# A change to a kernel

A Trainium2 kernel in Tile. Each change is traced through the code before it is run; then its result is given, and at the end why.

## The inputs

From the reference program:

~~~python
kernel_name = 'mk_macaron_d4_jaxref_r8_22bfd1'
~~~

The reference program's inputs, by name, type and shape:

~~~text
L0_attn_x: float32 [4, 1024, 128]
L0_attn_qkv_w: float32 [128, 384]
L0_attn_qkv_b: float32 [384]
L0_attn_out_w: float32 [128, 128]
L0_attn_out_b: float32 [128]
L0_attn_g_attn: float32 [128]
L0_attn_b_attn: float32 [128]
L0_attn_g1: float32 [128]
L0_attn_b1: float32 [128]
L0_attn_g2: float32 [128]
L0_attn_b2: float32 [128]
L0_attn_w_ctx: float32 [128, 128]
L0_attn_w_x: float32 [128, 128]
L0_attn_b_inl: float32 [128]
L0_attn_ff_w1: float32 [128, 512]
L0_attn_ff_b1: float32 [512]
L0_attn_ff_w2: float32 [512, 128]
L0_attn_ff_b2: float32 [128]
L0_ffn_w_gate: float32 [352, 128]
L0_ffn_w_up: float32 [352, 128]
L0_ffn_w_down: float32 [128, 352]
L1_attn_W_qkv: float32 [128, 384]
L1_attn_b_qkv: float32 [384]
L1_attn_W_out: float32 [128, 128]
L1_attn_b_out: float32 [128]
L1_ffn_gate_w: float32 [8, 128]
L1_ffn_gate_up_proj: float32 [8, 1024, 128]
L1_ffn_down_proj: float32 [8, 128, 512]
L2_attn_W_qkv: float32 [128, 384]
L2_attn_W_out: float32 [128, 128]
L2_ffn_shared_w1: float32 [512, 128]
L2_ffn_shared_w2: float32 [128, 512]
L2_ffn_experts_w1: float32 [8, 512, 128]
L2_ffn_experts_w2: float32 [8, 128, 512]
L2_ffn_gate_w: float32 [8, 128]
L3_attn_Wq: float32 [128, 128]
L3_attn_Wk: float32 [128, 128]
L3_attn_Wv: float32 [128, 128]
L3_attn_Wo: float32 [128, 128]
L3_ffn_w1_w: float32 [512, 128]
L3_ffn_w1_s: float32 [512]
L3_ffn_w2_w: float32 [512, 128]
L3_ffn_w2_s: float32 [512]
L3_ffn_h1_w: float32 [512, 512]
L3_ffn_h1_s: float32 [512]
L3_ffn_h2_w: float32 [512, 512]
L3_ffn_h2_s: float32 [512]
L3_ffn_w3_w: float32 [128, 512]
L3_ffn_w3_s: float32 [128]
~~~

## The kernel

This version passes the check below. Parts that the changes do not touch are left out, as marked.

~~~python
import math
from collections import deque
from contextlib import ExitStack
import numpy as np
import concourse.bacc as bacc
import concourse.bass as bass
import concourse.tile as tile
from concourse import mybir
from concourse.bass_utils import run_bass_kernel_spmd
from concourse.masks import make_identity
F32 = mybir.dt.float32
I32 = mybir.dt.int32
BF16 = mybir.dt.bfloat16
AF = mybir.ActivationFunctionType
ALU = mybir.AluOpType
AX = mybir.AxisListType
PSUM = bass.MemoryType.PSUM
SYNC = mybir.DependencyInfo(mybir.DependencyClass.Sync, mybir.DependencyReason.DATA)
P = 128
B, S, D = 4, 1024, 128
H, HD = 16, 8
NG = 4
BLK = 512
TPB = BLK // P
NBLK = B * S // BLK
NT = S // P
I0 = 352
C0 = I0 // 4
FP4_BLOCK = 16
E = 8
FF = 512
NC = FF // P
HALF = NBLK // 2
TT = 256
RT = TT // P
NTT = (2 * HALF * BLK - E) // TT + E
WIDE = 3 * FF
CHUNK = 16
WHOLE = 1.5 * 2.0**23
STEP = 1.5 * 2.0**22
NUM_ITERS = 8
DT = 0.1
LN_EPS = 1e-5
MASKED = -(2.0**100)
VW = (H - 1) * (HD + 1) + 32
LEAD = 6
QKS = 3
ISQ = 1.0 / math.sqrt(HD)
ROPE_BASE = 500000.0
def _columns(v):
    return np.ascontiguousarray(v.reshape(-1, P).T)
def _softmax_attn_weights(q, k, v, out_w, bq, bk, bv, out_b):
    ws = [q.reshape(D, D), k.reshape(D, D), v.reshape(D, D), out_w]
    vecs = [_columns(b.reshape(-1)) for b in (bq, bk, out_b)]
    return np.concatenate(ws, 1), np.concatenate(vecs, 1), np.tile(bv.reshape(1, D), (P, 1))
# ... lines 56 to 68 left out
def _layout(a):
    o = {"x": a["L0_attn_x"].reshape(B * S, D)}
    o["l0f_gu"] = np.concatenate(
        [a[f"L0_ffn_{n}"].reshape(4, C0, D).transpose(1, 0, 2) for n in ("w_gate", "w_up")], 1
    )
    o["l0f_down"] = a["L0_ffn_w_down"]
    def heads(m):
        return m.reshape(D, 3, H, HD)
# ... lines 77 to 99 left out
    def down(w):
        return w.reshape(-1, D, NC, P).transpose(3, 0, 2, 1)
    o["gates"] = np.concatenate([a["L1_ffn_gate_w"].T, a["L2_ffn_gate_w"].T], 1)
    def experts(up, dn):
        rows = np.concatenate([up.transpose(0, 2, 1), down(dn).reshape(P, -1, FF).transpose(1, 0, 2)], 2)
        return rows.reshape(-1, rows.shape[-1])
# ... lines 106 to 111 left out
    def wide(w):
        return w.reshape(w.shape[0], NC, P).transpose(2, 1, 0).reshape(P, -1)
    o["l3f_w"] = np.concatenate(
        [
            a["L3_ffn_w1_w"].T,
            a["L3_ffn_w2_w"].T,
            wide(a["L3_ffn_h1_w"]),
            wide(a["L3_ffn_h2_w"]),
            wide(a["L3_ffn_w3_w"]),
        ],
        1,
    )
    o["l3f_s"] = np.concatenate(
        [_columns(a[f"L3_ffn_{n}_s"]) for n in ("w1", "w2", "h1", "h2", "w3")], 1
    )
    return {k: np.ascontiguousarray(v) for k, v in o.items()}
LAYERS = (
    "l0_ffn", "l0_attn", "l0_ffn", "l1_ffn", "l1_attn", "l1_ffn",
    "l2_ffn", "l2_attn", "l2_ffn", "l3_ffn", "l3_attn", "l3_ffn",
)
TOGETHER = (2, 2)
ORDER = (
    ((0,), 0), ((1,), 1), (("mixtures", 2, 3), 2), ((), (3, 0)), ((4,), (3, 1)), ((5,), 4), ((), (5, 0)),
    ((6,), (5, 1)), ((), (6, 0)), ((7, 8), (6, 1)), ((), (8, 0)), ((9,), (8, 1)), (("-mixtures", 10), 9), ((11,), 11),
)
LANES = ("fetch", "ends", "front", "alone", "linear", "ahead")
def finish(steps):
    for _ in steps:
        pass
def woven(streams, width, apart):
    streams, active, since = deque(streams), [], apart
    while streams or active:
        if streams and len(active) < width and (since >= apart or not active):
            active.append(streams.popleft())
            since = 0
        for s in list(active):
            if next(s, active) is active:
                active.remove(s)
        since += 1
        yield
class _Kernel:
    def __init__(self, ctx, tc, ins, out):
        self.tc, self.nc, self.ins, self.out = tc, tc.nc, ins, out
        self.const = ctx.enter_context(tc.tile_pool(name="const", bufs=1))
        self.small = ctx.enter_context(tc.tile_pool(name="small", bufs=4))
        self.mix = ctx.enter_context(tc.tile_pool(name="mix", bufs=2))
        self.memory = ctx.enter_context(tc.tile_pool(name="memory", bufs=1, space=bass.MemoryType.DRAM))
        self.version = [0] * NBLK
        self.lanes = {name: deque() for name in LANES}
        self.ps_big = ctx.enter_context(tc.tile_pool(name="ps_big", bufs=2, space=PSUM))
        self.ps_one = ctx.enter_context(tc.tile_pool(name="ps_one", bufs=4, space=PSUM))
# ... lines 163 to 170 left out
    def big(self):
        return self.ps_big.tile([P, 2, BLK], F32, tag="big", name="big")
    def one(self, name="one"):
        return self.ps_one.tile([P, BLK], F32, tag="one", name=name)
    def acc(self):
        return self.one("acc")
    def tr(self):
        return self.one("tr")
    def constants(self):
        nc, c = self.nc, self.const
        self.ident = c.tile([P, P], F32, name="ident")
        make_identity(nc, self.ident)
        self.mask_qk = c.tile([P, P], BF16, name="mask_qk")
        self.ident_b = c.tile([P, P], BF16, name="ident_b")
# ... lines 185 to 190 left out
        self.ones = c.tile([P, 1], F32, name="ones")
        nc.gpsimd.memset(self.ones, 1.0)
        self.below = c.tile([P, P], F32, name="below")
# ... lines 194 to 198 left out
        self.earlier = c.tile([P, P + E], F32, name="earlier")
        same, early = self.earlier[:, P:], self.earlier[:, :P].rearrange("p (t e) -> p t e", e=E)
# ... lines 201 to 206 left out
        self.less = c.tile([P, E, E], F32, name="less")
# ... lines 208 to 212 left out
        self.tile_at, self.expert_at, self.lane = (
            c.tile([P, n], F32, name=name) for n, name in ((NTT, "tile_at"), (E, "expert_at"), (1, "lane"))
# ... lines 215 to 220 left out
        self.heads = c.tile([P, P + H], F32, name="heads")
# ... lines 222 to 234 left out
        self.order = c.tile([P, E], F32, name="order")
# ... lines 236 to 239 left out
        self.neg_half = c.tile([P, TPB], F32, name="neg_half")
        nc.gpsimd.memset(self.neg_half, -0.5)
    def load(self, name, pool=None):
        src = self.ins[name]
        t = (pool or self.const).tile(list(src.shape), src.dtype, name=name, tag=name, bufs=1)
        self.nc.sync.dma_start(out=t, in_=src)
        return t
    def load_x(self):
        self.x = []
        for blk in range(NBLK):
            t = self.const.tile([P, TPB, D], F32, name=f"x{blk}", tag=f"x{blk}")
            self.nc.sync.dma_start(
                out=t,
                in_=self.ins["x"][blk * BLK : (blk + 1) * BLK, :].rearrange("(t p) d -> p t d", p=P),
            )
            self.x.append(t)
            if blk == 0:
                self.fp4_weights()
    def load_weights(self):
        for name in (
            "l0a_w", "l0a_bv", "l0a_v", "l0a_w2", "gates", "l1a_w", "l1a_bv", "l1a_v",
            "l2a_w", "rope", "l3a_w", "l3f_s",
        ):
            setattr(self, name, self.load(name))
    def clear_rows(self):
        n = 23
        with self.tc.tile_pool(name="clear", bufs=1, side="right", reuse_waits="tile") as pool:
            zero = pool.tile([P, n * D], F32, name="zero")
            self.nc.gpsimd.memset(zero, 0.0)
            for rows in self.rows_in:
                for at in range(0, NTT * TT, n * P):
                    m = min(n, NTT * TT // P - at // P)
                    self.nc.sync.dma_start(
                        out=rows[at : at + m * P, :].rearrange("(p k) d -> p (k d)", k=m), in_=zero[:, : m * D]
                    )
            self.nc.sync.dma_start(out=self.nothing[:, :], in_=zero[:4, :S])
    def layernorm(self, dst, src):
        nc = self.nc
        st = self.small.tile([P, TPB, 6], F32, tag="ln_st", name="ln_st")
        mv = self.small.tile([P, TPB, 2], F32, tag="ln_mv", name="ln_mv")
        ve = self.small.tile([P, TPB], F32, tag="ln_ve", name="ln_ve")
        rs = self.small.tile([P, TPB], F32, tag="ln_rs", name="ln_rs")
# ... lines 282 to 293 left out
    def transposed(self, tiles):
        ps = self.tr()
        for i, t in enumerate(tiles):
            n = t.shape[-1]
            self.nc.tensor.transpose(ps[:n, i * P : (i + 1) * P], t, self.ident)
        return ps
    def tick(self):
        for lane in self.lanes.values():
            while lane and next(lane[0], lane) is lane:
                lane.popleft()
    def beside(self, lane, task):
        self.lanes[lane].append(task)
    def need(self, blk, version):
        while self.version[blk] < version:
            yield
    def normed(self, pool, blk, version, dst):
        yield from self.need(blk, version)
        xn = pool.tile([P, TPB, D], F32, tag="xn", name="xn", bufs=2)
        yield from self.layernorm(xn, self.x[blk])
        ps = self.transposed([xn[:, i, :] for i in range(TPB)])
        self.nc.scalar.copy(dst, ps)
        yield
    def residual(self, blk, yT, base=None):
        ps = self.transposed([yT[:, bass.ts(i, P)] for i in range(TPB)])
        x = self.x[blk]
        self.nc.vector.tensor_tensor(
            x, ps.rearrange("p (t d) -> p t d", d=D), x if base is None else base, ALU.add
        )
        self.version[blk] += 1
        yield
    def opened(self, name, side, bufs=2):
        stack = ExitStack()
        pool = stack.enter_context(self.tc.tile_pool(name=name, bufs=bufs, side=side, reuse_waits="tile"))
        return pool, stack.close
    def fp4(self, pool, src, p, n):
        nc, v = self.nc, self.nc.vector
        nb = n // FP4_BLOCK
        def t(tag, shape=(P, n)):
            return pool.tile(list(shape), F32, tag=f"fp4_{tag}{n}", name=f"fp4_{tag}")[:p]
        def blocks(a):
            return a.rearrange("p (b k) -> p b k", k=FP4_BLOCK)
        def spread(a):
            return a.unsqueeze(2).to_broadcast([p, nb, FP4_BLOCK])
# ... lines 337 to 351 left out
    def fp4_weights(self):
        nc = self.nc
        self.wguT = self.const.tile([P, 2, I0], F32, name="wguT")
        self.wdT = self.const.tile([C0, 4, P], F32, name="wdT")
        with self.tc.tile_pool(name="fp4w", bufs=1) as pool:
            gu, dn = (self.load(n, pool) for n in ("l0f_gu", "l0f_down"))
            def gate_up():
                q = yield from self.fp4(pool, gu.rearrange("p c d -> p (c d)"), C0, 8 * D)
                for j in range(2):
                    ps = self.tr()
                    for c in range(4):
                        nc.tensor.transpose(
                            ps[:, c * C0 : (c + 1) * C0], q[:, bass.ts(4 * j + c, D)], self.ident[:C0, :C0]
                        )
                    nc.scalar.copy(self.wguT[:, j, :], ps[:, :I0])
            def down():
                q = yield from self.fp4(pool, dn, P, I0)
                ps = self.transposed([q[:, bass.ts(c, C0)] for c in range(4)])
                nc.scalar.copy(self.wdT.rearrange("p c d -> p (c d)"), ps[:C0, :])
            finish(woven([gate_up(), down()], 2, 0))
    def l0_ffn(self, k):
        pool, close = self.opened("l0f", "left")
        yield from woven((self.l0_block(pool, blk, k) for blk in range(NBLK)), 2, 12)
        close()
    def l0_block(self, pool, blk, k):
        nc = self.nc
        yield from self.need(blk, k)
        xn = pool.tile([P, TPB, D], F32, tag="xn", name="xn")
        yield from self.layernorm(xn, self.x[blk])
        xq = yield from self.fp4(pool, xn.rearrange("p t d -> p (t d)"), P, BLK)
        ps = self.transposed([xq[:, bass.ts(i, P)] for i in range(TPB)])
        xqT = pool.tile([P, BLK], F32, tag="xqT", name="xqT")
        nc.scalar.copy(xqT, ps)
        yield
        out = self.acc()
        for pair in range(TPB // 2):
            h = pool.tile([P, 2, I0], F32, tag="h", name="h")
            for i in range(2):
                tok = bass.ts(2 * pair + i, P)
                gu = self.big()
                for j in range(2):
                    nc.tensor.matmul(
                        gu[:, j, :I0], lhsT=xqT[:, tok], rhs=self.wguT[:, j, :], start=True, stop=True
                    )
                nc.scalar.activation(h[:, i, :], gu[:, 0, :I0], AF.Silu)
                nc.vector.tensor_tensor(h[:, i, :], h[:, i, :], gu[:, 1, :I0], ALU.mult)
                yield
            hq = yield from self.fp4(pool, h.rearrange("p i f -> p (i f)"), P, 2 * I0)
            hqTs = []
            for i in range(2):
                ps = self.transposed([hq[:, i * I0 + c * C0 : i * I0 + (c + 1) * C0] for c in range(4)])
                hqT = pool.tile([C0, 4, P], F32, tag="hqT", name="hqT", bufs=4)
                nc.scalar.copy(hqT.rearrange("p c t -> p (c t)"), ps[:C0, :])
                hqTs.append(hqT)
                yield
            for i in range(2):
                for c in range(4):
                    nc.tensor.matmul(
                        out[:, bass.ts(2 * pair + i, D)], lhsT=hqTs[i][:, c, :], rhs=self.wdT[:, c, :],
                        start=c == 0, stop=c == 3,
                    )
                yield
        x = self.x[blk].rearrange("p t d -> p (t d)")
        nc.vector.scalar_tensor_tensor(x, out, 0.5, x, ALU.mult, ALU.add)
        self.version[blk] += 1
        yield
    def attention_tiles(self, pool):
        self.qks = [pool.tile([P, 2, S], F32, tag=f"qk{k}", name=f"qk{k}", bufs=1) for k in range(QKS)]
        self.vas = [pool.tile([P, NT, VW], F32, tag=f"va{k}", name=f"va{k}", bufs=1) for k in range(2)]
        for t in self.qks:
            self.nc.vector.memset(t[:, 0], 0.0)
            self.nc.gpsimd.memset(t[:, 1], 1.0)
        for t in self.vas:
            self.nc.gpsimd.memset(t, 1.0)
    def values(self, va, xnT, wv, bv):
        nc = self.nc
        for t4 in range(0, NT, TPB):
            ps = self.acc()
            for i in range(TPB):
                nc.tensor.matmul(
                    ps[:, bass.ts(i, D)], lhsT=xnT[:, bass.ts(t4 + i, P)], rhs=wv, start=True, stop=True
                )
            for i in range(TPB):
                nc.vector.tensor_tensor(
                    va[:, t4 + i, : H * (HD + 1)].rearrange("p (h d) -> p h d", d=HD + 1)[:, :, :HD],
                    ps[:, bass.ts(i, D)].rearrange("p (h d) -> p h d", d=HD),
                    bv.rearrange("p (h d) -> p h d", d=HD),
                    ALU.add,
                )
            yield
    def dense(self, qd, xnT, w, vecs):
        nc = self.nc
        for half in range(S // BLK):
            cols = bass.ts(half, BLK)
            ps = self.big()
            for j in range(2):
                nc.tensor.matmul(ps[:, j, :], lhsT=w[:, bass.ts(j, D)], rhs=xnT[:, cols], start=True, stop=True)
            nc.scalar.activation(qd[:, 0, cols], ps[:, 0, :], AF.Identity, bias=vecs[:, 0:1])
            nc.vector.tensor_scalar(qd[:, 1, cols], ps[:, 1, :], vecs[:, 1:2], None, ALU.add)
            yield
    def laid_out(self, n, qd):
        for i in range(4):
            at = (n % NG * 4 + i) * HD
            self.nc.sync.dma_start(out=self.qks[n % QKS][32 * i : 32 * i + HD], in_=qd[at : at + HD])
        if n >= QKS:
            self.nc.sync.dma_start(out=self.qks[n % QKS][HD::32, 0], in_=self.nothing[:, :])
    def maxima(self, pool, n, qb, causal):
# ... lines 459 to 461 left out
        mx = pool.tile([P, 4, TPB], F32, tag="mx", name="mx", bufs=2)
        part = None if one else pool.tile([P, 2, 4, TPB], F32, tag="part", name="part", bufs=2)
        for t in range(TPB):
            q = qb * TPB + t
            keys = (q + 1) * P if causal else S
            for c in range(0, keys, BLK):
                w = min(keys - c, BLK)
                diag = causal and c + w == keys
                for pair in range(2):
                    ps = self.big()
                    for j in range(2):
                        rows = slice(32 * (2 * pair + j), 32 * (2 * pair + j + 1))
                        nc.tensor.matmul(
                            ps[:, j, :w], lhsT=qk[rows, 0, bass.ts(q, P)], rhs=qk[rows, 1, c : c + w],
                            start=True, stop=not diag,
                        )
                    if diag:
                        for j in range(2):
                            nc.tensor.matmul(
                                ps[:, j, w - P : w], lhsT=self.ident_b, rhs=self.mask_qk, start=False, stop=True
                            )
                    to = mx if one else part[:, c // BLK]
                    nc.vector.tensor_reduce(
                        to[:, 2 * pair : 2 * pair + 2, t], ps[:, :, :w], AX.X, ALU.max, negate=True
                    )
                    yield
        if not one:
            nc.vector.tensor_tensor(mx, part[:, 0], part[:, 1], ALU.min)
        ps = self.tr()
        m = 4 * TPB
        nc.tensor.transpose(ps[:m, :P], mx.rearrange("p i t -> p (i t)"), self.ident)
        rows = pool.tile([m, P], F32, tag="mrows", name="mrows", bufs=2)
        nc.vector.tensor_copy(rows, ps[:m, :P])
        by = self.memory.tile([4, BLK], F32, tag="mrows", name="mrows", bufs=4)
        nc.sync.dma_start(out=by.rearrange("i (t q) -> (i t) q", q=P), in_=rows)
        nc.sync.dma_start(out=qk[HD::32, 0, bass.ts(qb, BLK)], in_=by)
    def softmax_attention(self, pool, behind, w, vecs, bv, causal, begin, end):
        nc = self.nc
        wv = w[:, 2 * D : 3 * D]
        laid, at_group, ended, steps, done = 0, 0, 0, 0, {}
        ats, qds, ready = {}, {}, set()
        nqb = S // BLK
        def start(b):
            xnT = pool.tile([P, S], F32, tag="xnT", name="xnT", bufs=1)
            yield from begin(b, xnT)
            while laid < b * NG:
                yield
            qds[b] = pool.tile([P, 2, S], F32, tag="qd", name="qd", bufs=1)
            yield from self.dense(qds[b], xnT, w, vecs)
            ready.add(b)
            while ended < b - 1:
                yield
            yield from self.values(self.vas[b % 2], xnT, wv, bv)
            ready.add((b, "values"))
        def lay(n):
            nonlocal laid
            self.laid_out(n, qds[n // NG])
            laid = n + 1
        def all_maxima():
            nonlocal steps
            while 0 not in ready:
                yield
            lay(0)
            for n in range(B * NG):
                b, g = divmod(n, NG)
                if g == 1 and b + 1 < B:
                    self.beside("ahead", start(b + 1))
                if n + 1 < B * NG:
                    while (n + 1) // NG not in ready or at_group < n - 1:
                        yield
                    lay(n + 1)
                for qb in range(nqb):
                    for _ in self.maxima(pool, n, qb, causal):
                        steps += 1
                        yield
                    done[n, qb] = steps
        pending, tails = deque(), deque()
        def summed(n, kc, es, off, out, last):
            b, g = divmod(n, NG)
            def half(k):
                if kc == 0 and k == 0:
                    out.append(self.acc())
                lo, hi = max(off, k * BLK // 2), (k + 1) * BLK // 2
                if kc == 0:
                    lo, hi = off, BLK * (1 - k)
                for i in range(4 if lo < hi else 0):
                    nc.tensor.matmul(
                        out[0][32 * i : 32 * i + 32, lo:hi],
                        lhsT=self.vas[b % 2][:, kc, (4 * g + i) * (HD + 1) :][:, :32],
                        rhs=es[i][:, lo:hi], start=kc == 0, stop=last and k == 1,
                    )
            return [lambda k=k: half(k) for k in range(2)]
        def divided(n, qb, out):
            nonlocal ended
            b, g = divmod(n, NG)
            un = pool.tile([P, BLK], F32, tag="un", name="un", bufs=2)
# ... lines 558 to 561 left out
            rec = self.small.tile([P, 4 * TPB], F32, tag="rec", name="rec")
# ... lines 563 to 569 left out
            if g == NG - 1 and qb == nqb - 1:
                ended = b + 1
                self.beside("ends", end(b, ats.pop(b)))
            yield
        def along():
            if tails and next(tails[0], tails) is tails:
                tails.popleft()
            if pending:
                pending.popleft()()
            while pending and not callable(pending[0]):
                tails.append(pending.popleft())
        self.beside("ahead", start(0))
        yield
        maxima = all_maxima()
        for n in range(B * NG):
            b, g = divmod(n, NG)
            if g == 0:
                while (b, "values") not in ready:
                    next(maxima, None)
                    yield
                ats[b] = behind.tile([P, NT, D], F32, tag="at", name="at", bufs=2)
            for qb in range(nqb):
                while (n, qb) not in done or steps < done[n, qb] + LEAD:
                    if next(maxima, maxima) is maxima:
                        break
                    yield
                at_group, qk, out = n, self.qks[n % QKS], []
                nk = (qb + 1) * TPB if causal else NT
                for kc in range(nk):
                    diag = causal and kc >= qb * TPB
                    off = (kc - qb * TPB) * P if diag else 0
                    es = [None] * 4
                    for pair in (1, 0):
                        for i in (2 * pair, 2 * pair + 1):
# ... lines 604 to 609 left out
                            es[i] = pool.tile([P, BLK], F32, tag="es", name="es", bufs=10)
# ... lines 611 to 625 left out
    def projected(self, pool, at, half, w, bias=None):
        nc = self.nc
        ps = self.transposed([at[:, half * TPB + i, :] for i in range(TPB)])
        aT = pool.tile([P, BLK], F32, tag="aT", name="aT", bufs=1)
        nc.scalar.copy(aT, ps)
        yield
        ps = self.acc()
        nc.tensor.matmul(ps, lhsT=w, rhs=aT, start=True, stop=True)
        yT = pool.tile([P, BLK], F32, tag="yT", name="yT", bufs=2)
        if bias is None:
            nc.scalar.copy(yT, ps)
        else:
            nc.scalar.activation(yT, ps, AF.Identity, bias=bias)
        yield
        return yT
    def l1_attn(self, k):
        w, vecs = self.l1a_w, self.l1a_v
        pool, close = self.opened("l1a", "right")
        self.attention_tiles(pool)
        def begin(b, xnT):
            for half in range(2):
                yield from self.normed(pool, 2 * b + half, k, xnT[:, bass.ts(half, BLK)])
        def end(b, at):
            for half in range(2):
                yT = yield from self.projected(pool, at, half, w[:, -D:], vecs[:, 2:3])
                yield from self.residual(2 * b + half, yT)
            if b == B - 1:
                close()
        yield from self.softmax_attention(pool, pool, w, vecs, self.l1a_bv, False, begin, end)
    def l0_attn(self, k):
# ... lines 656 to 662 left out
        w_ctx, w_x, ff_w1, ff_w2 = w2[:, :D], w2[:, D : 2 * D], w2[:, 2 * D : 2 * D + FF], w2[:, 2 * D + FF :]
        behind, close_behind = self.opened("l0e", "right")
        pool, close = self.opened("l0a", "right")
        self.attention_tiles(pool)
        zs_of = {}
        def affine(pool, z, g, b, dst):
            zn = pool.tile([P, TPB, D], F32, tag="zn", name="zn", bufs=2)
            yield from self.layernorm(zn, z)
            ps = self.transposed([zn[:, i, :] for i in range(TPB)])
            nc.vector.tensor_scalar(dst, ps, g, b, ALU.mult, ALU.add)
            yield
        def begin(b, xnT):
            zs_of[b] = []
            for half in range(2):
                yield from self.need(2 * b + half, k)
                z = behind.tile([P, TPB, D], F32, tag="z", name="z", bufs=6)
                yield from self.layernorm(z, self.x[2 * b + half])
                yield from affine(pool, z, g_attn, b_attn, xnT[:, bass.ts(half, BLK)])
                zs_of[b].append(z)
        def end(b, at):
            zs = zs_of.pop(b)
            ctxs, xss = [], []
            for half in range(2):
# ... lines 686 to 691 left out
                xs = behind.tile([P, BLK], F32, tag="xs", name="xs", bufs=2)
# ... lines 693 to 695 left out
            for it in range(NUM_ITERS):
                for half in range(2):
                    xs, vs = xss[half], vss[half]
                    ps = self.acc()
                    nc.tensor.matmul(ps, lhsT=w_ctx, rhs=ctxs[half], start=True, stop=False)
                    nc.tensor.matmul(ps, lhsT=w_x, rhs=xs, start=False, stop=True)
                    u = behind.tile([P, BLK], F32, tag="u", name="u")
                    nc.scalar.activation(u, ps, AF.Tanh, bias=b_inl)
                    nc.vector.tensor_tensor(u, u, xs, ALU.subtract)
                    if vs is None:
                        vs = behind.tile([P, BLK], F32, tag="vs", name="vs")
                        nc.vector.tensor_scalar(vs, u, DT, None, ALU.mult)
                        vss[half] = vs
                    else:
                        nc.vector.tensor_tensor(u, u, vs, ALU.subtract)
                        nc.vector.scalar_tensor_tensor(vs, u, DT, vs, ALU.mult, ALU.add)
                    nc.vector.scalar_tensor_tensor(xs, vs, DT, xs, ALU.mult, ALU.add)
                    yield
            for half in range(2):
# ... lines 715 to 718 left out
                hT = behind.tile([P, BLK], F32, tag="hT", name="hT", bufs=1)
                yield from affine(behind, z, g2, b2, hT)
                nc.gpsimd.tensor_tensor(z, z, self.x[2 * b + half], ALU.add)
                gT = behind.tile([P, NC, BLK], F32, tag="gT", name="gT", bufs=1)
# ... lines 723 to 737 left out
                yT = behind.tile([P, BLK], F32, tag="yT", name="yT", bufs=2)
# ... lines 739 to 745 left out
    def router(self, pool, lg, n, from_logits, w1, w2):
        nc, v = self.nc, self.nc.vector
        def t(tag, shape):
            size = CHUNK * (E if len(shape) > 1 else 1)
            a = pool.tile([P, size], F32, tag=f"r_{tag}", name=f"r_{tag}", bufs=1)[:, : math.prod(shape)]
            return a.rearrange("p (n e) -> p n e", e=E) if len(shape) > 1 else a
        def spread(a):
            return a.unsqueeze(2).to_broadcast([P, n, E])
        order = self.order.unsqueeze(1).to_broadcast([P, n, E])
        key = lg
        if not from_logits:
            top, total, key = t("top", (n,)), t("total", (n,)), t("probs", (n, E))
            v.tensor_reduce(top, lg, AX.X, ALU.max)
# ... lines 759 to 763 left out
        def best(tag, key):
            m, mark, at = t(f"m{tag}", (n,)), t(f"mark{tag}", (n, E)), t(f"at{tag}", (n,))
            v.tensor_reduce(m, key, AX.X, ALU.max)
            v.tensor_tensor(mark, key, spread(m), ALU.is_equal)
            v.tensor_tensor(mark, mark, order, ALU.mult)
            v.tensor_reduce(at, mark, AX.X, ALU.max)
            v.tensor_tensor(mark, mark, spread(at), ALU.is_equal)
            return m, mark
# ... lines 772 to 778 left out
        if from_logits:
# ... lines 780 to 784 left out
            v.tensor_tensor(w2, w2, w1, ALU.mult)
        else:
            v.tensor_tensor(w2, m1, m2, ALU.add)
            v.reciprocal(w2, w2)
# ... lines 789 to 792 left out
    def placed(self, pool, marks, state, n, rows):
        nc, v = self.nc, self.nc.vector
        kept = ("left", "end", "total", "experts")
        def t(tag, shape, dtype=F32):
            name = f"p_{tag}{n}" if n in shape[:1] or (2, n) == shape else f"p_{tag}"
            name = name if tag not in kept else f"p_{tag}"
            return pool.tile([P, *shape], dtype, tag=name, name=name, bufs=2 if tag in kept else 1)
        def spread(a, k=n):
            return a.unsqueeze(1).to_broadcast([P, k, E])
        if not state:
            for key, m in (("left", E), ("end", E), ("total", 1), ("experts", NTT)):
                state[key] = t(key, (m,))
                nc.gpsimd.memset(state[key], 0.0)
        left, end, total, experts = (state[k] for k in ("left", "end", "total", "experts"))
        mark = t("mark", (n, E))
        v.tensor_tensor(mark, *marks, ALU.add)
        flat = mark.rearrange("p t e -> p (t e)")
        m = n * E
        ps = self.acc()
        nc.tensor.matmul(ps[:m, :1], lhsT=flat, rhs=self.ones, start=True, stop=True)
        sums = t("sums", (P,))[:m]
        v.tensor_copy(sums, ps[:m, :1].to_broadcast([m, P]))
        yield
        ps = self.acc()
        nc.tensor.matmul(ps[:, P : P + E], lhsT=sums, rhs=self.earlier[:m, P:], start=True, stop=True)
        nc.tensor.matmul(ps[:, :m], lhsT=self.below, rhs=flat, start=True, stop=False)
# ... lines 819 to 826 left out
        new, at, to = (t(x, (E,)) for x in ("new", "at", "to"))
        v.tensor_tensor(new, count, left, ALU.subtract)
        v.tensor_scalar(new, new, 0.0, 1.0 / TT, ALU.max, ALU.mult)
        v.tensor_scalar(new, new, 0.5 - 0.5 / TT, WHOLE, ALU.add, ALU.add)
        v.tensor_scalar(new, new, WHOLE, float(TT), ALU.subtract, ALU.mult)
        before = t("before", (E, E))
# ... lines 833 to 837 left out
        v.tensor_tensor(jump, at, end, ALU.subtract)
        v.tensor_tensor(shift, end, left, ALU.subtract)
        yield
        row = t("row", (n, E))
        v.tensor_tensor(row, rank, spread(left), ALU.is_ge)
        v.tensor_tensor(row, row, spread(jump), ALU.mult)
        v.tensor_tensor(row, row, spread(shift), ALU.add)
# ... lines 845 to 852 left out
        tiles = self.tile_at.unsqueeze(2).to_broadcast([P, NTT, E])
# ... lines 854 to 860 left out
        v.tensor_tensor(state["experts"], experts, owner, ALU.add)
        opened = t("opened", (E,))
        v.tensor_scalar(opened, new, 0.0, None, ALU.is_gt)
        v.tensor_tensor(to, to, end, ALU.subtract)
        v.tensor_tensor(to, to, opened, ALU.mult)
        state["end"] = t("end", (E,))
        v.tensor_tensor(state["end"], end, to, ALU.add)
        v.tensor_tensor(count, new, count, ALU.subtract)
        state["left"] = t("left", (E,))
        v.tensor_tensor(state["left"], left, count, ALU.add)
        last = t("last", (1,))
        v.tensor_reduce(last, new, AX.X, ALU.add)
        state["total"] = t("total", (1,))
        v.tensor_tensor(state["total"], total, last, ALU.add)
    def apart(self, puts):
        self.groups = getattr(self, "groups", 0) + 1
        for put in puts:
            self.tc.add_to_no_dep_group(f"puts{self.groups}", put.ins)
        for put in puts:
            self.tc.declare_no_dep(put.ins, group=f"puts{self.groups}", reason="distinct rows")
    def linear_attention(self, k, side, w, rope):
        nc, v = self.nc, self.nc.vector
        QK = 2 * D
        pool, close = self.opened("la", side)
        def batch(b):
            xnT = pool.tile([P, S], F32, tag="xnT", name="xnT")
            for half in range(2):
                yield from self.normed(pool, 2 * b + half, k, xnT[:, bass.ts(half, BLK)])
            feat = pool.tile([P, NT, QK], F32, tag="feat", name="feat")
            va = pool.tile([P, NT, D + 1], F32, tag="va", name="va")
            nc.gpsimd.memset(va[:, :, D : D + 1], 1.0)
            for t2 in range(0, NT, 2):
# ... lines 893 to 900 left out
                if rope is not None:
                    turned = pool.tile([P, 2, QK], F32, tag="turned", name="turned")
                    part = pool.tile([P, 2, QK], F32, tag="part", name="part")
# ... lines 904 to 916 left out
                ex = pool.tile([P, 2, QK], F32, tag="ex", name="ex")
# ... lines 918 to 920 left out
                yield
            ps = self.acc()
            for t in range(NT):
                nc.tensor.matmul(
                    ps[:, : D + 1], lhsT=feat[:, t, D:], rhs=va[:, t, :], start=t == 0, stop=t == NT - 1
                )
            kv = pool.tile([P, D + H], F32, tag="kv", name="kv")
            ksum = self.small.tile([P, 1], F32, tag="ksum", name="ksum")
# ... lines 929 to 932 left out
            at = pool.tile([P, NT, D], F32, tag="at", name="at")
            qTs = []
            for half in range(2):
                ps = self.transposed([feat[:, half * TPB + i, :D] for i in range(TPB)])
                qT = pool.tile([P, BLK], F32, tag="qT", name="qT", bufs=4)
# ... lines 938 to 940 left out
            for half in range(2):
# ... lines 942 to 946 left out
                den = self.small.tile([P, TPB, H], F32, tag="den", name="den")
                v.tensor_scalar(
                    den, num[:, :, D : D + H], 1e-6, None, ALU.add if rope is None else ALU.max
                )
                v.reciprocal(den, den)
# ... lines 952 to 958 left out
            for half in range(2):
                yT = yield from self.projected(pool, at, half, w[:, 3 * D :])
                yield from self.residual(2 * b + half, yT)
        def steps():
            for b in range(0, B, 2):
                yield from woven((batch(b + i) for i in range(2)), 2, 10)
            close()
        self.beside("linear", steps())
        yield
    def l2_attn(self, k):
        return self.linear_attention(k, "right", self.l2a_w, self.rope)
    def l3_attn(self, k):
        return self.linear_attention(k, "left", self.l3a_w, None)
    def l3_ffn(self, k):
        nc = self.nc
        if not hasattr(self, "l3f"):
            self.l3f, self.close_l3f = self.opened("l3f", "right")
            self.l3f_w = self.load("l3f_w", self.l3f)
        pool, w, s = self.l3f, self.l3f_w, self.l3f_s
# ... lines 978 to 980 left out
        def scale(i, c):
            return s[:, i * NC + c : i * NC + c + 1]
        xnTs = {}
        def start(two):
            for blk in (two, two + 1):
                xnT = pool.tile([P, BLK], F32, tag="xnT", name="xnT", bufs=4)
                yield from self.normed(pool, blk, k, xnT)
                xnTs[blk] = xnT
        self.beside("ahead", start(0))
        yield
        for two in range(0, NBLK, 2):
            hs = []
            for blk in (two, two + 1):
                while blk not in xnTs:
                    yield
                xnT = xnTs.pop(blk)
                h = pool.tile([P, NC, BLK], F32, tag="h", name="h", bufs=4)
                for c in range(NC):
                    ps = self.big()
                    for j, m in enumerate((w1, w2)):
                        nc.tensor.matmul(ps[:, j, :], lhsT=m[:, bass.ts(c, P)], rhs=xnT, start=True, stop=True)
                    nc.scalar.activation(h[:, c, :], ps[:, 0, :], AF.Silu, scale=scale(0, c))
# ... lines 1003 to 1006 left out
                hs.append(h)
            if two + 2 < NBLK:
                self.beside("ahead", start(two + 2))
            for i0, m in ((2, h1), (3, h2)):
                for z in range(2):
                    h = pool.tile([P, NC, BLK], F32, tag="h", name="h", bufs=4)
                    for pair in range(NC // 2):
                        ps = self.big()
                        for j in range(2):
                            for i in range(NC):
                                nc.tensor.matmul(
                                    ps[:, j, :],
                                    lhsT=m[:, i * FF + (2 * pair + j) * P : i * FF + (2 * pair + j + 1) * P],
                                    rhs=hs[z][:, i, :], start=i == 0, stop=i == NC - 1,
                                )
                        for j in range(2):
                            c = 2 * pair + j
                            nc.scalar.activation(h[:, c, :], ps[:, j, :], AF.Gelu, scale=scale(i0, c))
                        yield
                    hs[z] = h
            for z, blk in enumerate((two, two + 1)):
                ps = self.acc()
                for c in range(NC):
                    nc.tensor.matmul(
                        ps, lhsT=w3[:, bass.ts(c, D)], rhs=hs[z][:, c, :], start=c == 0, stop=c == NC - 1
                    )
                yT = pool.tile([P, BLK], F32, tag="yT", name="yT", bufs=2)
                nc.vector.tensor_scalar(yT, ps, scale(4, 0), 0.5, ALU.mult, ALU.mult)
                self.beside("ends", self.residual(blk, yT))
                yield
    def store(self, blk):
        yield from self.need(blk, len(LAYERS))
        self.nc.sync.dma_start(
            out=self.out[blk * BLK : (blk + 1) * BLK, :].rearrange("(t p) d -> p t d", p=P), in_=self.x[blk]
        )
    def run(self):
        layers = {
            k: _Mixture(self, k, name) if name in _Mixture.KINDS else getattr(self, name)(k)
            for k, name in enumerate(LAYERS)
        }
        turns = [z for _, z in ORDER]
        for n, (begun, turn) in enumerate(ORDER):
            mixture = isinstance(turn, tuple)
            while mixture and layers[turn[0]].halves[turn[1]].which is None:
                self.tick()
            for z in begun:
                if z == "mixtures":
                    self.mixtures, close = self.opened(z, "left")
                    self.shared_w = self.load("l2s_w", self.mixtures)
                elif z == "-mixtures":
                    while self.lanes["front"] or self.lanes["alone"]:
                        self.tick()
                    close()
                    for blk in range(NBLK):
                        self.beside("alone", self.store(blk))
                elif isinstance(layers[z], _Mixture):
                    layers[z].begin()
                else:
                    next(layers[z])
            if mixture:
                behind = turns[n + 1]
                behind = layers[behind[0]].halves[behind[1]] if isinstance(behind, tuple) else None
                steps = layers[turn[0]].tiles(layers[turn[0]].halves[turn[1]], behind)
            else:
                steps = layers[turn]
            for _ in steps:
                self.tick()
        while any(self.lanes.values()):
            self.tick()
        self.close_l3f()
class _Half:
    def __init__(self, mixture, h):
        self.mixture, self.h, self.which, self.puts, self.fetched = mixture, h, None, [], deque()
        self.state, self.todo = {}, 0
class _Mixture:
    KINDS = {"l1_ffn": ("l1f_w", 0, False), "l2_ffn": ("l2f_w", 1, True)}
    def __init__(self, k, number, kind):
        self.k, self.number = k, number
        name, at, self.plain = self.KINDS[kind]
        self.weights, self.gate = k.ins[name], k.gates[:, at * E : (at + 1) * E]
        self.halves = [_Half(self, h) for h in range(2)]
        self.xs, self.shared = {}, set()
    def begin(self):
        k = self.k
        self.rows = k.mix.tile([P, 2, NBLK * TPB], I32, tag="rows", name="rows")
        self.scales = k.mix.tile([P, 2, NBLK * TPB], F32, tag="weights", name="weights")
        for half in self.halves:
            first = half.h * HALF
            for n in TOGETHER:
                k.beside("front", self.front(half, first, n))
                first += n
        if self.plain:
            for blk in range(NBLK):
                k.beside("alone", self.alone(blk))
    def front(self, half, first, blocks):
        k, nc, pool = self.k, self.k.nc, self.k.mixtures
        n, xns = blocks * TPB, []
        lg = pool.tile([P, CHUNK, E], F32, tag="lg", name="lg", bufs=2)
        for i in range(blocks):
            blk = first + i
            yield from k.need(blk, self.number)
            xn = pool.tile([P, TPB, D], F32, tag="xn", name="xn", bufs=max(TOGETHER) + 1)
            yield from k.layernorm(xn, k.x[blk])
            ps = k.transposed([xn[:, i, :] for i in range(TPB)])
            xnT = pool.tile([P, BLK], F32, tag="xnT", name="xnT", bufs=2)
            nc.scalar.copy(xnT, ps)
            self.xs[blk] = xnT
            yield
            ps = k.acc()
            for t in range(TPB):
                nc.tensor.matmul(
# ... lines 1118 to 1123 left out
            yield
        these = slice(first * TPB, first * TPB + n)
        scales = (self.scales[:, i, these] for i in range(2))
        marks = yield from k.router(pool, lg[:, :n, :], n, self.plain, *scales)
        yield from k.placed(pool, marks, half.state, n, self.rows[:, :, these])
        half.todo += blocks
        if half.todo == HALF:
            which = pool.tile([P, NTT], I32, tag="which", name="which")
# ... lines 1132 to 1144 left out
    def alone(self, blk):
        k, nc, pool, w = self.k, self.k.nc, self.k.mixtures, self.k.shared_w
        while blk not in self.xs:
            yield
        xT = self.xs.pop(blk)
        out, waiting = None, []
        for c in range(0, NC + 2, 2):
            if c < NC:
# ... lines 1153 to 1155 left out
                h = pool.tile([P, 2, BLK], F32, tag="h", name="h", bufs=3)
                nc.scalar.activation(h, ps, AF.Silu)
            if waiting:
                out = out or k.acc()
                for z, g in waiting:
                    nc.tensor.matmul(
                        out, lhsT=w[:, FF + z * D :][:, :D], rhs=g, start=z == 0, stop=z == NC - 1
                    )
            waiting = [(c + j, h[:, j, :]) for j in range(2)] if c < NC else []
            yield
        yT = pool.tile([P, BLK], F32, tag="yT", name="yT", bufs=1)
# ... lines 1167 to 1173 left out
    def fetch(self, half, j):
        k, nc, pool = self.k, self.k.nc, self.k.mixtures
        width = self.weights.shape[-1]
        w = pool.tile([P, WIDE], F32, tag="w", name="w", bufs=3)
# ... lines 1178 to 1181 left out
        xr = pool.tile([P, RT, D], F32, tag="xr", name="xr", bufs=3)
# ... lines 1183 to 1186 left out
        for put in half.puts:
            k.tc.add_manual_dep(got.ins, put.ins.name, SYNC, reason="its rows")
        half.fetched.append((w, xr))
    def tiles(self, half, behind):
        k, nc, pool = self.k, self.k.nc, self.k.mixtures
        many = 4 if self.plain else 2
        low = (1 if self.plain else 2) * FF
        waiting, leaving, outs = [], iter(()), {}
        def turned(xr):
            ps = k.transposed([xr[:, i, :] for i in range(RT)])
            xT = pool.tile([P, TT], F32, tag="xT", name="xT", bufs=2)
            nc.scalar.copy(xT, ps[:, :TT])
            return xT
        def leave(j, out):
            yT = pool.tile([P, TT], F32, tag="yo", name="yo", bufs=2)
            nc.vector.tensor_copy(yT, out[:, :TT])
            yield
            ps = k.transposed([yT[:, bass.ts(i, P)] for i in range(RT)])
            yr = pool.tile([P, TT], F32, tag="yr", name="yr", bufs=2)
            nc.vector.tensor_copy(yr, ps[:, :TT])
            nc.sync.dma_start(
                out=k.rows_out[half.h][j * TT : (j + 1) * TT, :].rearrange("(p t) d -> p (t d)", t=RT), in_=yr
            )
            yield
        def downs():
            nonlocal waiting, leaving
            old, waiting = waiting, []
            for j, w, c, h in old:
                if c == 0:
                    outs[j] = k.acc()
                nc.tensor.matmul(
                    outs[j][:, :TT], lhsT=w[:, low + c * D :][:, :D], rhs=h, start=c == 0, stop=c == NC - 1
                )
                if c == NC - 1:
                    finish(leaving)
                    leaving = leave(j, outs.pop(j))
        for j in range(len(half.fetched), 2):
            self.fetch(half, j)
        xT, ahead = None, None
        for j in range(NTT):
            w, xr = half.fetched.popleft()
            xT = ahead or turned(xr)
            for c in range(0, NC, many):
                ps = k.big().rearrange("p j (i t) -> p (j i) t", t=TT)
                cols = [c + i for i in range(many)] + ([] if self.plain else [NC + c + i for i in range(many)])
                for i, col in enumerate(cols):
                    nc.tensor.matmul(ps[:, i, :], lhsT=w[:, bass.ts(col, P)], rhs=xT, start=True, stop=True)
                h = pool.tile([P, 4, TT], F32, tag="h", name="h", bufs=3)[:, :many]
                nc.scalar.activation(h, ps[:, :many, :], AF.Silu)
                if not self.plain:
                    nc.vector.tensor_tensor(h, h, ps[:, many:, :], ALU.mult)
                next(leaving, None)
                yield
                if c + many == NC:
                    ahead = turned(half.fetched[0][1]) if half.fetched else None
                downs()
                waiting = [(j, w, c + i, h[:, i, :]) for i in range(many)]
                if c == 0:
                    if j + 2 < NTT:
                        self.fetch(half, j + 2)
                    elif behind and behind.which is not None:
                        behind.mixture.fetch(behind, j + 2 - NTT)
                next(leaving, None)
                yield
        downs()
        yield
        finish(leaving)
        k.beside("fetch", self.back(half))
    def back(self, half):
        k, nc = self.k, self.k.nc
        blks = range(half.h * HALF, (half.h + 1) * HALF)
        def add(blk, ys):
            while self.plain and blk not in self.shared:
                yield
            for y, t, i in ys:
                x = k.x[blk][:, t % TPB, :]
                nc.vector.scalar_tensor_tensor(x, y, self.scales[:, i, t : t + 1], x, ALU.mult, ALU.add)
                if t % 2 and i:
                    yield
            k.version[blk] += 1
        last = iter(())
        for blk in blks:
            ys = []
            for t in range(blk * TPB, (blk + 1) * TPB):
                for i in range(2):
                    y = k.mix.tile([P, D], F32, tag="y", name="y", bufs=4 * TPB)
# ... lines 1273 to 1281 left out
def program(arrays):
    nc = bacc.Bacc("TRN2", target_bir_lowering=False, num_devices=1)
    ins = {
        k: nc.dram_tensor(f"in_{k}", v.shape, mybir.dt.from_np(v.dtype), kind="ExternalInput").ap()
        for k, v in arrays.items()
    }
    out = nc.dram_tensor("out", (B * S, D), F32, kind="ExternalOutput").ap()
    with tile.TileContext(nc) as tc, ExitStack() as ctx:
        _Kernel(ctx, tc, ins, out).run()
    return nc
def kernel(**inputs):
    arrays = _layout({k: np.asarray(v) for k, v in inputs.items()})
    nc = program(arrays)
    r = run_bass_kernel_spmd(nc, [{f"in_{k}": v for k, v in arrays.items()}], core_ids=[0])
    return r.results[0]["out"].reshape(B, S, D)
~~~

## The check

Each version is built for the chip and then run in the instruction-level simulator with its race detector on. The run must end, and the outputs must be finite and agree with the reference within bounds. A version can fail by a data race, a semaphore race, a deadlock, NaN or inf, wrong values, a read of memory that it has not written, or a refusal by the build. The simulator fills memory that was never written with NaN and refuses most reads of bytes that still belong to an earlier tile. Tile gives a tile its slot at its first write; tiles of one tag take their slots in the order in which the code first writes them, while other ready work may be reordered; a deadlock over slots is found when the kernel is built.

## Change 1, to the kernel above

~~~diff
--- before.py
+++ after.py
@@ -131,10 +131,10 @@
 )
 TOGETHER = (2, 2)
 ORDER = (
-    ((0,), 0), ((1,), 1), (("mixtures", 2, 3), 2), ((), (3, 0)), ((4,), (3, 1)), ((5,), 4), ((), (5, 0)),
+    ((0,), 0), ((1,), 1), (("mixtures", 3), None), ((), (3, 0)), ((4,), (3, 1)), ((5,), 4), ((), (5, 0)),
     ((6,), (5, 1)), ((), (6, 0)), ((7, 8), (6, 1)), ((), (8, 0)), ((9,), (8, 1)), (("-mixtures", 10), 9), ((11,), 11),
 )
-LANES = ("fetch", "ends", "front", "alone", "linear", "ahead")
+LANES = ("fetch", "ends", "front", "alone", "linear", "ffn", "ahead")
 def finish(steps):
     for _ in steps:
         pass
@@ -370,9 +370,26 @@
                 nc.scalar.copy(self.wdT.rearrange("p c d -> p (c d)"), ps[:C0, :])
             finish(woven([gate_up(), down()], 2, 0))
     def l0_ffn(self, k):
-        pool, close = self.opened("l0f", "left")
-        yield from woven((self.l0_block(pool, blk, k) for blk in range(NBLK)), 2, 12)
-        close()
+        pool, close = self.opened("l0f", "right", bufs=1)
+        def pair(blk, k):
+            also, close = self.opened("l0f1", "left", bufs=1)
+            yield from woven((self.l0_block(p, blk + i, k) for i, p in enumerate((pool, also))), 2, 5)
+            close()
+        def others():
+            yield from self.need(0, k + 1)
+            for blk in range(2, NBLK, 2):
+                for i in range(2):
+                    yield from self.l0_block(pool, blk + i, k)
+                if blk > 2:
+                    for i in range(2):
+                        yield from self.l0_block(pool, blk - 4 + i, k + 2)
+            for blk in (NBLK - 4, NBLK - 3):
+                yield from self.l0_block(pool, blk, k + 2)
+            yield from self.need(NBLK - 2, k + 2)
+            yield from pair(NBLK - 2, k + 2)
+            close()
+        self.beside("ffn", others())
+        yield from pair(0, k)
     def l0_block(self, pool, blk, k):
         nc = self.nc
         yield from self.need(blk, k)
@@ -383,7 +400,7 @@
         xqT = pool.tile([P, BLK], F32, tag="xqT", name="xqT")
         nc.scalar.copy(xqT, ps)
         yield
-        out = self.acc()
+        x = self.x[blk].rearrange("p t d -> p (t d)")
         for pair in range(TPB // 2):
             h = pool.tile([P, 2, I0], F32, tag="h", name="h")
             for i in range(2):
@@ -400,21 +417,22 @@
             hqTs = []
             for i in range(2):
                 ps = self.transposed([hq[:, i * I0 + c * C0 : i * I0 + (c + 1) * C0] for c in range(4)])
-                hqT = pool.tile([C0, 4, P], F32, tag="hqT", name="hqT", bufs=4)
+                hqT = pool.tile([C0, 4, P], F32, tag="hqT", name="hqT", bufs=2)
                 nc.scalar.copy(hqT.rearrange("p c t -> p (c t)"), ps[:C0, :])
                 hqTs.append(hqT)
                 yield
+            out = self.acc()
             for i in range(2):
                 for c in range(4):
                     nc.tensor.matmul(
-                        out[:, bass.ts(2 * pair + i, D)], lhsT=hqTs[i][:, c, :], rhs=self.wdT[:, c, :],
+                        out[:, bass.ts(i, D)], lhsT=hqTs[i][:, c, :], rhs=self.wdT[:, c, :],
                         start=c == 0, stop=c == 3,
                     )
-                yield
-        x = self.x[blk].rearrange("p t d -> p (t d)")
-        nc.vector.scalar_tensor_tensor(x, out, 0.5, x, ALU.mult, ALU.add)
-        self.version[blk] += 1
-        yield
+            these = x[:, bass.ts(pair, 2 * D)]
+            nc.vector.scalar_tensor_tensor(these, out[:, : 2 * D], 0.5, these, ALU.mult, ALU.add)
+            if pair == TPB // 2 - 1:
+                self.version[blk] += 1
+            yield
     def attention_tiles(self, pool):
         self.qks = [pool.tile([P, 2, S], F32, tag=f"qk{k}", name=f"qk{k}", bufs=1) for k in range(QKS)]
         self.vas = [pool.tile([P, NT, VW], F32, tag=f"va{k}", name=f"va{k}", bufs=1) for k in range(2)]
@@ -1043,6 +1061,7 @@
         layers = {
             k: _Mixture(self, k, name) if name in _Mixture.KINDS else getattr(self, name)(k)
             for k, name in enumerate(LAYERS)
+            if k != 2
         }
         turns = [z for _, z in ORDER]
         for n, (begun, turn) in enumerate(ORDER):
@@ -1068,7 +1087,7 @@
                 behind = layers[behind[0]].halves[behind[1]] if isinstance(behind, tuple) else None
                 steps = layers[turn[0]].tiles(layers[turn[0]].halves[turn[1]], behind)
             else:
-                steps = layers[turn]
+                steps = layers[turn] if turn is not None else ()
             for _ in steps:
                 self.tick()
         while any(self.lanes.values()):
~~~

### Trace

1. Hunks in order.
 - `ORDER`: entry 2 becomes `(("mixtures", 3), None)`, so layer 2 is never begun or run as a turn.
 - `LANES`: gains `"ffn"`, ticked just before `"ahead"`.
 - `l0_ffn`: pool `l0f` moves to the right side with bufs=1 and stays open. A second pool `l0f1` (left, bufs=1) serves the second block of the pairs 0,1 and later 6,7. `others()` does the rest for versions 0 and 2.
 - `l0_block`: the PSUM tile `out` (tag `one`) is now made per pair, after the transposes; `hqT` has 2 bufs; x is updated in two halves of 256 columns.
 - `run`: layer 2 is skipped in the dict, and a `None` turn gives no steps.

2. Does each block get its versions in order? `LAYERS[0]` is the only `l0_ffn` left, with k=0. `pair(0, 0)` brings blocks 0 and 1 to version 1. In `others()`:
 - blk=2: blocks 2,3 at 0.
 - blk=4: blocks 4,5 at 0, then `blk - 4 + i` = 0,1 at 2.
 - blk=6: blocks 6,7 at 0, then 2,3 at 2.
 - After the loop: (4, 5) at 2, then `pair(6, 2)` handles 6,7.
 Each block is run once at 0 and once at 2, reaching 3 after the attention. `_Mixture.front` needs `self.number` = 3. The count agrees.

3. Can the lanes wait on each other for ever? Blocks 6,7 at version 0 sit behind blocks 0,1 at version 2, which need `end(0)` on lane `ends`. That is queued when `ended = 1`, at the last group of batch 0. Batch 0 itself needs blocks 0,1 at version 1, and the maxima of its last group also wait until batch 1 is in `ready`, so for blocks 2,3. Batch 1's values need blocks 2,3, done first in `others()`. `start(2)` needs blocks 4,5, also before any wait for version 2, and `ended >= 1`. `start(3)` needs 6,7 and `ended >= 2`. The main loop runs `along()` for batches 1 and 2 meanwhile. `end(0)` needs nothing from batch 3. No cycle.

4. Is `z` (bufs=6) exhausted? Two per batch; batches 0, 1 and 2 may be live together. Batch 3's `z` follows `yield from self.need(2 * b + half, k)`, and block 6 reaches version 1 only after blocks 0,1 have version 2. Batch 0's tiles are therefore finished in code order.

5. Is pool `l0f` with bufs=1 shared by two streams? `others()` starts with `need(0, k + 1)`. Block 0, the user of `pool` in the first pair, raises its version after its last instruction; block 1 uses `also`. In the last pair `others()` is itself the driver and runs nothing else. One stream per pool at all times.

6. Inside one block with one slot per tag: `xn` is last read in the first `fp4`. `h` of pair 0 is read by `fp4` before pair 1 writes `h`. `hqT` has two live tiles, i=0 and 1, both read by the eight matmuls before pair 1. `hq` is read by the transposes before the next `fp4` of n=704. The tags carry n, so 512 and 704 differ. The inside of `fp4` is partly left out, but `fp4w` is a bufs=1 pool running the same generator, so its tags tolerate one slot. No slot cycle shows.

7. PSUM `one` has 4 slots. The new `out` is written, read by `scalar_tensor_tensor`, and only then comes a `yield`, so it is never held across another stream's code. Each `ps` from `transposed` is copied at once. The attention holds its accumulating `out`, and possibly the previous one until `divided` reads it: at most two among the printed lines, plus one transient. Formerly an FFN block held its `out` across yields, from pair 0's matmuls to the last update; the FFN's own pressure falls. `gu` (tag `big`) is also finished before its yield.

8. Is the accumulation still right? Within pair 0, i=0 writes columns 0:128 with start at c=0 through c=3, then i=1 writes 128:256. The Trainium skill's PSUM page says a first matmul clears written bits over the bank, not data. Group i=0 is complete by then, so its values stay. Pair 1 has its own tile. Nothing reads columns 256:512, and the reader takes `out[:, : 2 * D]`, fully written.

9. Is the x slice right? `x` is [P, 512]; pair 0 gives 0:256 and pair 1 gives 256:512, matching tokens `2 * pair + i`. The in-place VectorE op takes one PSUM input and one SBUF input, which is legal. The normalised copy was taken before either update. The version rises only at pair 1. Attention readers of x (`z` layernorm, the GpSimd add in `end`) come before version 2, and the later block waits for 2. Tile orders these accesses as tracked tiles.

10. `small` tags have 4 slots and layernorm yields. Concurrent callers during attention: ffn, ahead, ends, three in all. At the last pair: one `front`, block 6, and block 7 or, before it, the tail of `end(3)`, three. During the first pair: two. Within 4.

11. Pool stacks. Right: `l0f` opens, then `l0e` and `l0a` above it. `l0f` closes after `pair(6, 2)`, which needs version 2 of blocks 6 and 7 and a whole FFN block, so the tail of `end(3)` has time to close `l0e`; those close lines are left out. `l1a` opens only once `halves[1].which` is set. That needs block 7 at version 3, then layernorm, router and placement with many yields, while `others()` needs a couple of ticks to close. Left: the first `l0f1` closes before layer 1 begins. The second opens after `end(3)` has run its 16 iteration yields and more, by which time the main attention generator should have ended and `mixtures` is below. It closes long before `-mixtures`. Nested properly.

12. Does `None` disturb `behind`? `turns[n + 1]` is read only for mixture turns, n >= 3. `isinstance(None, tuple)` is false, so the `which` loop is skipped, and nothing else looks up layer 2. Turn (3, 0) now runs while `ffn` may still be busy; if the second half is not ready, `behind.which is not None` is false and the fetch waits for its own turn.

13. Space. `l0f` plus `l0f1` equals the old bufs=2 pool (xn, xqT, h doubled, hqT 2+2), so the stretch with `mixtures` and `l0e` is unchanged. New is `l0f` beside `l0a` and `l0e`. Printed tiles:
 - `l0a` about 73 kB: qk 24.6, va 6.1, es 20.5, qd 8.2, xnT, un and zn 4.1 each, rest small.
 - `l0e` about 53 kB.
 - const, mix and small about 51 kB, plus `rope`.
 - `l0f` 11 kB plus the `fp4` tiles.
 This leaves around 20 kB for `fp4` and `rope`. A full-width `fp4` tag pair costs 4.9 kB, and the number of them is hidden. The total cannot be formed; this stays as a risk, not a finding.

14. Weighing. No printed line gives a race, a stale read, a wrong value or a cycle. The riskiest new access is the half-block x update beside the attention's reads, closed by `yield from self.need(blk, k)` with the version raised only at the last pair. The remaining doubt is space in the attention phase, and after it the order of pool closings on hidden lines. The forecast is that the version passes.

Verdict before the run: it passes the check (chance of passing: 80 in 100).

### Result

The version passed the check. It also gave the right result on a Trainium2 chip.

## Why change 1 passed

A near version deadlocked:

~~~text
DeadlockException: Deadlock detected!
Tile xqT_338 (needed by I-339, InstTensorCopy from kernel.py::400) is waiting for a slot of tag 'xqT' (without tag= or offset=, a tile's tag is its name) of pool 'l0f' (bufs=1); all of that tag's slots are held by xqT_305.
If the tiles on a line above must be live at the same time, raise bufs= for their tag or give some of them another tag.
  line 1312, in kernel: nc = program(arrays)
  line 1307, in program: with tile.TileContext(nc) as tc, ExitStack() as ctx:
~~~

From that version to this one:

~~~diff
--- before.py
+++ after.py
@@ -377,4 +377,5 @@
             close()
         def others():
+            yield from self.need(0, k + 1)
             for blk in range(2, NBLK, 2):
                 for i in range(2):
~~~

The place most easily broken is pool `l0f`, opened with `bufs=1` and used by two drivers: block 0 in `pair(0, k)` and blocks 2 onward in `others()`, which runs on lane "ffn" while the turn runs. `yield from self.need(0, k + 1)` keeps them apart. Block 0 raises its version only after its last instruction, and block 1 uses `also`, so block 2 takes its first tile of `l0f` when block 0 has issued everything.

The near version differs only by lacking that line. Block 2 passes its own need at once and interleaves with block 0. The message names tag `xqT`, pool `l0f` and one slot: xqT_338 waits while xqT_305 holds it. Which blocks own them is not named; likely xqT_305 is block 0's. An `xqT` stays live through both pairs, read last by pair 1's `lhsT=xqT[:, tok]`. Those late reads first-write the `gu` tiles of pair 1, tag `big`, and these are queued behind the second block's `gu` tiles, which need its own `xqT`; that closes the circle.

The rule, from the task's statement and the message: tiles of one tag take slots in the order the code first writes them, so with one slot a second stream that starts before the first has issued its last reader can close a cycle. Step 5 gives this line; step 3 finds no wait cycle in the lanes.

The trace in hindsight. Step 5 decided it: one stream per pool at all times, through `need(0, k + 1)`.

One number is false. Step 13's "va 6.1" should be 10.7 kB: 2 tiles of 8 x 167 x 4 = 5344 bytes. The printed `l0a` tiles named there then sum to about 76.3 kB before the small ones, not "about 73 kB". The build accepted the version, so the space doubt is settled.

Step 6 leaves out `xqT`, the tile live across both pairs; step 5 covers it. Step 6's view inside `fp4`, step 11's closing order of `l0e` and second opening of `l0f1`, and step 13's total rested on left-out lines or estimates; the pass settles them for this version. Step 14 ranked the x update as riskiest, though the near run points to step 5's line.

To carry over. When a pool drops to `bufs=1` and serves generators driven from both a turn and a lane, check that the second starts only after the first has issued the last reader of its longest-lived tile, and find the version wait that enforces it.
